# A change to a kernel

A Trainium2 kernel in raw Bass. Each change is traced through the code before it is run; then its result is given, and at the end why.

## The inputs

The reference program's inputs, by name, type and shape:

~~~text
x: float32 [8, 56, 256]
ctx_2048: float32 [8, 1500, 256]
mask_BxS2_bk0: bool [8, 1500]
L0_ffn_router_w: float32 [8, 256]
L0_ffn_down_w: float32 [8, 16, 256]
L0_ffn_up_w: float32 [8, 256, 16]
L1_ffn_router_w: float32 [16, 256]
L1_ffn_w_gate: float32 [16, 256, 176]
L1_ffn_w_up: float32 [16, 256, 176]
L1_ffn_w_down: float32 [16, 176, 256]
L1_ffn_sh_gate: float32 [256, 704]
L1_ffn_sh_up: float32 [256, 704]
L1_ffn_sh_down: float32 [704, 256]
L1_ffn_sh_gate_w: float32 [256, 1]
L2_xattn_Wq: float32 [256, 256]
L2_xattn_bq: float32 [256]
L2_xattn_Wkv: float32 [256, 512]
L2_xattn_bkv: float32 [512]
L2_xattn_Wp: float32 [256, 256]
L2_xattn_bp: float32 [256]
L2_ffn_router_w: float32 [8, 256]
L2_ffn_w1: float32 [8, 256, 64]
L2_ffn_w2: float32 [8, 64, 256]
L2_ffn_w3: float32 [8, 256, 64]
L3_xattn_wq: float32 [256, 2048]
L3_xattn_wk: float32 [256, 512]
L3_xattn_wv: float32 [256, 512]
L3_xattn_wo: float32 [2048, 256]
L3_xattn_wk_ctx: float32 [256, 512]
L3_xattn_wv_ctx: float32 [256, 512]
L3_xattn_q_norm_w: float32 [128]
L3_xattn_k_norm_w: float32 [128]
L3_ffn_gate_w: float32 [256, 16]
L3_ffn_w1: float32 [16, 256, 128]
L3_ffn_w2: float32 [16, 128, 256]
L3_ffn_w3: float32 [16, 256, 128]
L3_ffn_ws1: float32 [256, 256]
L3_ffn_ws2: float32 [256, 256]
L3_ffn_ws3: float32 [256, 256]
~~~

## The kernel

This version passes the check below. Parts that the changes do not touch are left out, as marked.

~~~python
from contextlib import ExitStack
import numpy as np
import concourse.bass as bass
from concourse import mybir
F32 = mybir.dt.float32
F32R = mybir.dt.float32r
BF16 = mybir.dt.bfloat16
FP16 = mybir.dt.float16
U8 = mybir.dt.uint8
U16 = mybir.dt.uint16
ALU = mybir.AluOpType
ACT = mybir.ActivationFunctionType
# ... lines 13 to 17 left out
NT = B * SLOT // 128
TOK = NT * 128
# ... lines 20 to 28 left out
        self.sem, self.base = sem, 0
    def at(self, n):
        return self.base + n
# ... lines 32 to 35 left out
        self.sem, self.n = sem, 0
# ... lines 37 to 44 left out
        core.signals[name] = Signal(core.ctx.enter_context(core.nc.semaphore(name)))
    return core.signals[name]
def open_core(nc, ctx, dram):
    core = Core()
    core.nc, core.ctx, core.dram, core.signals = nc, ctx, dram, {}
    def sb(name, shape, dt):
        return ctx.enter_context(nc.sbuf_tensor(name, shape, dt))
    core.x = sb("x_tok", [128, NT, D], F32)
    core.hn = sb("h_tok", [128, NT, D], F32)
    core.hT = sb("h_dim", [128, KC, TOK], F32)
    core.ident = sb("ident", [128, 128], F32)
    core.ident_b = sb("ident_b", [128, 128], BF16)
    core.halfneg = sb("halfneg", [128, 32], F32)
    core.pick = sb("pick", [128, 2], F32)
    core.dve = Chain(ctx.enter_context(nc.semaphore("dve_step")))
    core.act = Chain(ctx.enter_context(nc.semaphore("act_step")))
    core.pool = Chain(ctx.enter_context(nc.semaphore("pool_step")))
    return core
def stage_start(core):
# ... lines 64 to 66 left out
    with nc.Block() as block:
# ... lines 68 to 82 left out
        def _(dve):
# ... lines 84 to 86 left out
            dve.tensor_copy(core.ident_b[:, :], core.ident[:, :]).then_inc(zeroed.sem, 1)
    loaded.close(16 * (B + 2))
    zeroed.close(3)
def stage_norm(core):
# ... lines 91 to 93 left out
    with ExitStack() as st:
# ... lines 95 to 98 left out
        ps = st.enter_context(nc.psum_tensor(f"ln_ps{normed.base}", [128, KC, TOK], F32))
# ... lines 100 to 135 left out
    sig = {n: signal(core, n) for n in (
        "ctx_loaded", "ctxT_loaded", "mask_loaded", "mask_ready", "ma_scored", "ma_max", "ma_exp",
        "ma_turned", "ma_probs_dve", "ma_probs_act", "ma_read", "ma_added")}
# ... lines 139 to 233 left out
                    for c in range(4 * r, 4 * r + 4):
                        last = pe.transpose(ps[0:CH, t % 2, r, (c % 4) * 128:(c % 4 + 1) * 128],
                                            probs[:, t % 2, c * CH:(c + 1) * CH], core.ident[:, :])
                    last.then_inc(sig["ma_turned"].sem, 1)
                for j in range(2):
                    b = 2 * t + j
                    pe.wait_ge(core.cN_loaded[b % 4].sem, core.cN_loaded[b % 4].at(16 * (b // 4 + 1)))
                if t >= 2:
                    pe.wait_ge(sig["ma_added"].sem, sig["ma_added"].at(t - 1))
                for c in range(NCH):
                    if c == 0:
                        pe.wait_ge(sig["ma_probs_dve"].sem, sig["ma_probs_dve"].at(2 * t + 1))
                    if c == 4:
                        pe.wait_ge(sig["ma_probs_act"].sem, sig["ma_probs_act"].at(t + 1))
                    if c == 8:
                        pe.wait_ge(sig["ma_probs_dve"].sem, sig["ma_probs_dve"].at(2 * t + 2))
                    for j in range(2):
                        b = 2 * t + j
                        last = pe.matmul(po[SLOT * j:SLOT * (j + 1), t % 2, 0:D],
                                         probsT[:, c, SLOT * j:SLOT * (j + 1)], cN[:, b % 4, c, :],
                                         start=(c == 0), stop=(c == NCH - 1))
                last.then_inc(sig["ma_read"].sem, 1)
    sig["mask_loaded"].close(32); sig["mask_ready"].close(2)
    for n, k in (("ma_scored", NT), ("ma_max", NT), ("ma_exp", NT), ("ma_turned", NB * NT), ("ma_probs_dve", 2 * NT),
                 ("ma_probs_act", NT), ("ma_read", NT), ("ma_added", NT)):
        sig[n].close(k)
    for s in core.cN_loaded:
        s.close(32)
def spread(ap, axis, n):
    ap = ap.unsqueeze(axis)
    shape = list(ap.shape)
    shape[axis] = n
    return ap.broadcast_to(shape)
def split3(core, dve, parts, value, rest):
    core.dve.link(dve, dve.tensor_copy(parts[0], value))
    core.dve.link(dve, dve.tensor_tensor(rest, value, parts[0], ALU.subtract))
    core.dve.link(dve, dve.tensor_copy(parts[1], rest))
    core.dve.link(dve, dve.tensor_tensor(rest, rest, parts[1], ALU.subtract))
    core.dve.link(dve, dve.tensor_copy(parts[2], rest))
def stage_experts(core, tag, experts, top, chunks, gated, weighing, low=False, shared=None):
    nc, dram = core.nc, core.dram
    E = experts
    ER = E + (shared == "sigmoid")
    G = E + (shared is not None)
    WID = (2 * KC * 128 if gated else KC * 128) + D
    RING = 4
    names = ("ex_logits", "ex_shift", "ex_exp", "ex_parts", "ex_gatesT", "ex_gates", "ex_consts",
             "ex_cast", "ex_hi", "ex_lo", "ex_h_hi", "ex_hidden", "ex_silu", "ex_used", "ex_act", "ex_down", "ex_router_loaded")
    sig = {n: signal(core, n) for n in names}
    wsig = [signal(core, f"ex_weights_loaded{j}") for j in range(RING)]
    with ExitStack() as st:
        def sb(name, shape, dt):
            return st.enter_context(nc.sbuf_tensor(tag + name, shape, dt))
        rw = sb("rw", [128, KC, ER], F32)
        tri = sb("tri", [128, E, E], F32)
        lg = sb("lg", [128, NT, ER], F32)
        mx = sb("mx", [128, NT], F32)
        sh = sb("sh", [128, NT, ER], F32)
        es = sb("es", [128, NT, E], F32)
        es1 = sb("es1", [128, NT, 1], F32)
        over = sb("over", [128, NT, E, E], F32)
        same = sb("same", [128, NT, E, E], F32)
        rank = sb("rank", [128, NT, E], F32)
        norm = sb("norm", [128, NT], F32)
        gates = sb("gates", [128, NT, G], F32)
        rest = sb("rest", [128, NT, G], F32)
        parts = sb("parts", [128, NT, 3, G], BF16)
        gT = sb("gT", [3 * G, TOK], BF16)
        w = sb("w", [128, RING, WID], F32)
        rep = sb("rep", [3 * G, RING, 128], BF16)
        sg = sb("sg", [128, 2, B * S], F32)
        hid = sb("hid", [128, 2, B * S], BF16 if low else F32)
        a = sb("a", [128, 2, TOK], F32)
        HID = WID - D
        if not low:
            hTp = sb("hTp", [128, 2, KC, TOK], F32R)
            wp = sb("wp", [128, 2, 2, HID], F32R)
        if low:
            hTb = sb("hTb", [128, KC, TOK], BF16)
            wb = sb("wb", [128, 2, 2 * KC * 128 + D], BF16)
# ... lines 314 to 321 stand in the diff
        @block.sync
        def _(sp):
            sp.dma_start(rw[:, :, :], dram[tag + "router"]).then_inc(sig["ex_router_loaded"].sem, 16)
            sp.dma_start(tri[:, :, :], dram[f"tri{E}"]).then_inc(sig["ex_router_loaded"].sem, 16)
            for c in range(chunks):
                if c >= RING:
                    sp.wait_ge(sig["ex_down"].sem, sig["ex_down"].at(c - RING + 1))
                load = wsig[c % RING]
                sp.dma_start(w[:, c % RING, :], dram[tag + "w"][c]).then_inc(load.sem, 16)
                sp.dma_start(rep[:, c % RING, :].bitcast(U16), dram[tag + "rep"][:, c * 128:(c + 1) * 128]).then_inc(load.sem, 16)
        def loaded(eng, c):
            eng.wait_ge(wsig[c % RING].sem, wsig[c % RING].at(32 * (c // RING + 1)))
        @block.vector
        def _(dve):
            link = lambda ins: core.dve.link(dve, ins)
            if low:
                dve.tensor_copy(hTb[:, :, :], core.hT[:, :, :]).then_inc(sig["ex_consts"].sem, 1)
            def w_lo(c):
                if low or c >= chunks:
                    return
                dve.wait_ge(sig["ex_hi"].sem, sig["ex_hi"].at(c + 1))
                dve.tensor_tensor(wp[:, c % 2, 1, :], w[:, c % RING, 0:HID], wp[:, c % 2, 0, :], ALU.subtract)\
                   .then_inc(sig["ex_lo"].sem, 1)
            dve.memset(a[:, :, :], 0.0).then_inc(sig["ex_consts"].sem, 1)
            if not low:
                dve.wait_ge(sig["ex_h_hi"].sem, sig["ex_h_hi"].at(1))
                dve.tensor_tensor(hTp[:, 1, :, :], core.hT[:, :, :], hTp[:, 0, :, :], ALU.subtract)\
                   .then_inc(sig["ex_consts"].sem, 1)
                w_lo(0)
                w_lo(1)
            dve.wait_ge(sig["ex_logits"].sem, sig["ex_logits"].at(1))
            link(dve.tensor_copy(lg[:, :, :], logits))
            link(dve.tensor_reduce(mx[:, :], lg[:, :, 0:E], AX.X, ALU.max))
            if shared == "sigmoid":
                dve.tensor_scalar(sh[:, :, E:ER], lg[:, :, E:ER], -1.0, None, ALU.mult)\
                   .then_inc(sig["ex_shift"].sem, 1)
            dve.tensor_tensor(sh[:, :, 0:E], lg[:, :, 0:E], spread(mx[:, :], 2, E), ALU.subtract)\
               .then_inc(sig["ex_shift"].sem, 1)
            dve.wait_ge(sig["ex_router_loaded"].sem, sig["ex_router_loaded"].at(32))
            mine, other = spread(lg[:, :, 0:E], 3, E), spread(lg[:, :, 0:E], 2, E)
            dve_over = dve.tensor_tensor(over[:, :, :, :], other, mine, ALU.is_gt)
            link(dve_over)
            link(dve.tensor_tensor(same[:, :, :, :], other, mine, ALU.is_equal))
            link(dve.tensor_tensor(same[:, :, :, :], same[:, :, :, :], spread(tri[:, :, :], 1, NT), ALU.mult))
            link(dve.tensor_tensor(over[:, :, :, :], over[:, :, :, :], same[:, :, :, :], ALU.add))
            link(dve.tensor_reduce(rank[:, :, :], over[:, :, :, :], AX.X, ALU.add))
            link(dve.tensor_scalar(rank[:, :, :], rank[:, :, :], float(top), None, ALU.is_lt))
            dve.wait_ge(sig["ex_exp"].sem, sig["ex_exp"].at(1 + (shared == "sigmoid")))
            if weighing == "chosen":
                link(dve.tensor_tensor(es[:, :, :], es[:, :, :], rank[:, :, :], ALU.mult))
            link(dve.tensor_reduce(norm[:, :], es[:, :, :], AX.X, ALU.add))
            link(dve.reciprocal(norm[:, :], norm[:, :]))
            link(dve.tensor_tensor(gates[:, :, 0:E], es[:, :, :], spread(norm[:, :], 2, E), ALU.mult))
            if weighing != "chosen":
                link(dve.tensor_tensor(gates[:, :, 0:E], gates[:, :, 0:E], rank[:, :, :], ALU.mult))
            if weighing == "renormed":
                link(dve.tensor_reduce(norm[:, :], gates[:, :, 0:E], AX.X, ALU.add))
                link(dve.tensor_scalar(norm[:, :], norm[:, :], 1e-9, None, ALU.max))
                link(dve.reciprocal(norm[:, :], norm[:, :]))
                link(dve.tensor_tensor(gates[:, :, 0:E], gates[:, :, 0:E], spread(norm[:, :], 2, E), ALU.mult))
            if shared == "sigmoid":
                link(dve.tensor_scalar(es1[:, :, :], es1[:, :, :], 1.0, None, ALU.add))
                link(dve.reciprocal(gates[:, :, E:G], es1[:, :, :]))
            elif shared == "one":
                link(dve.memset(gates[:, :, E:G], 1.0))
            split3(core, dve, [parts[:, :, n, :] for n in range(3)], gates[:, :, :], rest[:, :, :])
            dve.tensor_copy(rest[:, :, :], gates[:, :, :]).then_inc(sig["ex_parts"].sem, 1)
            dve.wait_ge(sig["ex_gatesT"].sem, sig["ex_gatesT"].at(1))
            dve.tensor_copy(gT[:, :], gps).then_inc(sig["ex_gates"].sem, 1)
            for c in range(chunks):
                if low:
                    loaded(dve, c)
                    if c >= 2:
                        dve.wait_ge(sig["ex_down"].sem, sig["ex_down"].at(c - 1))
                    link(dve.tensor_copy(wb[:, c % 2, :], w[:, c % RING, :]))
                    dve.tensor_copy(wd[:, c % 2, :], wb[:, c % 2, WID - D:WID]).then_inc(sig["ex_cast"].sem, 1)
                dve.wait_ge(sig["ex_silu"].sem, sig["ex_silu"].at(c + 1))
                if gated:
                    link(dve.tensor_tensor(hid[:, c % 2, :], sg[:, c % 2, :], psw[:, c % 2, 1, 0:B * S], ALU.mult))
                if c >= 2:
                    dve.wait_ge(sig["ex_down"].sem, sig["ex_down"].at(c - 1))
                src = hid if gated else sg
                dve.tensor_tensor(tok(a[:, c % 2, :]), src[:, c % 2, :].rearrange("p (b s) -> p b s", s=S),
                                  psw[:, c % 2, 2, 0:B * S].rearrange("p (b s) -> p b s", s=S),
                                  ALU.mult).then_inc(sig["ex_act"].sem, 1)
                w_lo(c + 2)
            dve.wait_ge(sig["ex_down"].sem, sig["ex_down"].at(chunks))
            dve.tensor_tensor(core.x[:, :, :], psy[:, :, :], core.x[:, :, :], ALU.add).then_inc(sig["ex_used"].sem, 1)
        @block.scalar
        def _(act):
            def w_hi(c):
                if low or c >= chunks:
                    return
                loaded(act, c)
                act.activation(wp[:, c % 2, 0, :], w[:, c % RING, 0:HID], ACT.Copy).then_inc(sig["ex_hi"].sem, 1)
            if not low:
                act.activation(hTp[:, 0, :, :], core.hT[:, :, :], ACT.Copy).then_inc(sig["ex_h_hi"].sem, 1)
                w_hi(0)
                w_hi(1)
            act.wait_ge(sig["ex_shift"].sem, sig["ex_shift"].at(1 + (shared == "sigmoid")))
            act.activation(es[:, :, :], sh[:, :, 0:E], ACT.Exp).then_inc(sig["ex_exp"].sem, 1)
            if shared == "sigmoid":
                act.activation(es1[:, :, :], sh[:, :, E:ER], ACT.Exp).then_inc(sig["ex_exp"].sem, 1)
            for c in range(chunks):
                act.wait_ge(sig["ex_hidden"].sem, sig["ex_hidden"].at(c + 1))
                if c >= 2:
                    act.wait_ge(sig["ex_act"].sem, sig["ex_act"].at(c - 1))
                act.activation(sg[:, c % 2, :], psw[:, c % 2, 0, 0:B * S], ACT.Silu).then_inc(sig["ex_silu"].sem, 1)
                w_hi(c + 2)
        @block.tensor
        def _(pe):
            pe.wait_ge(sig["ex_router_loaded"].sem, sig["ex_router_loaded"].at(32))
            for t in range(NT):
                for k in range(KC):
# ... lines 436 to 451 stand in the diff
                    pe.wait_ge(sig["ex_cast"].sem, sig["ex_cast"].at(c + 1))
                else:
                    pe.wait_ge(sig["ex_lo"].sem, sig["ex_lo"].at(c + 1))
                for n in range(2 if gated else 1):
                    passes = [(k, x, y) for k in range(KC) for x, y in (PASSES[:1] if low else PASSES)]
                    for k, x, y in passes:
                        at = (n * KC + k) * 128
# ... lines 459 to 466 stand in the diff
                for t in range(NT):
# ... lines 468 to 477 stand in the diff
                 ("ex_gates", 1), ("ex_consts", 2), ("ex_hi", chunks * (not low)), ("ex_lo", chunks * (not low)),
                 ("ex_h_hi", 1 - low), ("ex_cast", chunks * low), ("ex_hidden", chunks),
                 ("ex_silu", chunks), ("ex_used", 1), ("ex_act", chunks), ("ex_down", chunks),
                 ("ex_router_loaded", 32)):
        sig[n].close(k)
    for j in range(RING):
        wsig[j].close(32 * len(range(j, chunks, RING)))
EXPERTS = {
    "L0": (8, 2, 16, 0), "L1": (16, 4, 176, 704), "L2": (8, 2, 64, 0), "L3": (16, 4, 128, 256)}
def chunks_of(tag):
    e, _, i, s = EXPERTS[tag]
    return -(-(e * i + s) // 128)
H2 = 16
HD2 = D // H2
KEYS = B * M
QC = 4
TQ = B * S
INV127 = 1.0 / 127.0
NC2 = KEYS // CH
HALFK = KEYS // 2
SEG = 500
UN = HALFK // SEG
PART = 3 * HD2
ROWS = PART + 2
KBUF, QBUF = 3, 4
RING = 20
QUADS = NC2 // 4
TILES = 7
GPH = NC2 // 2
SLOTS = (0, 1, 2)
COLS = 2 * UN
AHEAD = 9
BEHIND = 3
VPART = 4
TURNS = "ABAPABABAPABAABAPABABAPABAABAPABABAPABA"
def stage_keys(core):
    nc, dram = core.nc, core.dram
    NG = KEYS // (QC * CH)
    names = ("lin_w", "lin_bias", "made", "copied", "kv_quantised", "turned", "kv_hi", "kv_lo", "kv_v_read",
             "kv_c_hi", "kv_c_lo", "kv_scaled", "kv_rounded")
    sig = {n: signal(core, n) for n in names}
    stored_v = [signal(core, f"v_stored{j}") for j in range(2)]
    stored_k = [signal(core, f"k_stored{j}") for j in range(2)]
    minus_stored = signal(core, "stored_once")
    with ExitStack() as st:
        sb = lambda n, s, d: st.enter_context(nc.sbuf_tensor("kv_" + n, s, d))
        w = sb("w", [128, KC, 2 * D], F32)
        bias = sb("bias", [3, 2 * D], F32)
        b_h = sb("b_h", [3, 2 * D], BF16)
        b_3 = sb("b_3", [128, 2 * D], F32R)
        ones = sb("ones", [128, 128], F32R)
        wp = sb("wp", [128, 2, KC, 2 * D], F32R)
        cp = sb("cp", [128, 2, 2, KC, QC * CH], F32R)
        kv = sb("kv", [CH, 2, QC, 2 * D], F32)
        am = sb("am", [CH, QC * H2], F32)
        sc = sb("sc", [CH, 2, QC * H2], F32)
        rs = sb("rs", [CH, 2, QC * H2], F32)
        k16 = sb("k16", [CH, 2, QC * D], FP16)
        kq = sb("kq", [CH, 2, QC * D], F32)
        kT = sb("kT", [128, 2, 2, KC, QC * CH], F32R)
        va = sb("va", [CH, D], F32)
        minus = sb("minus", [2, HALFK // 10], F32)
        ps = st.enter_context(nc.psum_tensor("kv_ps", [128, 2, 512], F32))
        pt = st.enter_context(nc.psum_tensor("kv_pt", [128, 2, KC, 512], F32))
        queries = Queries(core, st)
        block = st.enter_context(nc.Block())
        heads = lambda ap: ap.rearrange("p (n d) -> p n d", d=HD2)
        def store_k(sp, q):
            sp.wait_ge(sig["kv_lo"].sem, sig["kv_lo"].at(q + 1))
            if q >= 2:
                sp.wait_ge(stored_k[q % 2].sem, stored_k[q % 2].at(64 * (q // 2)))
            n = QC // 2 * CH
            for p in range(2):
                for h in range(KC):
                    sp.dma_start(dram["k_parts"][p, :, h * 128:(h + 1) * 128, q * n:(q + 1) * n].rearrange("a r n -> r a n"),
                                 kT[:, q % 2, p, h, :].rearrange("r (a n) -> r a n", a=2).bitcast(F32))\
                      .then_inc(stored_k[q % 2].sem, 16)
        def keys_hi(act, q):
            act.wait_ge(sig["turned"].sem, sig["turned"].at(q + 1))
            if q >= 2:
# ... lines 558 to 740 left out
    at = SLOT * (h % 2)
# ... lines 742 to 746 left out
class Queries:
    def __init__(self, core, st):
        self.core = core
        nc = core.nc
        names = ("q_w", "q_bias", "q_made", "q_ready", "q_turned", "q_copied", "q_stored")
        self.sig = {n: signal(core, n) for n in names}
# ... lines 753 to 765 left out
        core, sig = self.core, self.sig
# ... lines 767 to 769 left out
        core, sig = self.core, self.sig
# ... lines 771 to 777 left out
        core, sig = self.core, self.sig
# ... lines 779 to 782 left out
        core, sig = self.core, self.sig
# ... lines 784 to 791 left out
        core, sig, q = self.core, self.sig, self.q
# ... lines 793 to 803 left out
    def turned(self, pe):
        core, sig = self.core, self.sig
        pe.wait_ge(sig["q_ready"].sem, sig["q_ready"].at(1))
        for k in range(KC):
            for t in range(NT):
                last = pe.transpose(self.ps[:, k * TOK + t * 128:k * TOK + (t + 1) * 128],
# ... lines 810 to 812 left out
        sig = self.sig
# ... lines 814 to 837 left out
    sem = {n: core.ctx.enter_context(nc.semaphore(n)) for n in names}
# ... lines 839 to 1168 left out
    sig = {n: signal(core, n) for n in names}
# ... lines 1170 to 1300 left out
def stage_grouped_attention(core):
# ... lines 1302 to 1306 left out
    sem = {n: core.ctx.enter_context(nc.semaphore(n)) for n in names}
    scale = HDG ** -0.5
    with ExitStack() as st:
# ... lines 1310 to 1394 left out
        def _(pe):
# ... lines 1396 to 1465 left out
            def products(b, k, chunks):
                m = UNITS * b + 2 * k + 2
                if chunks[0] == 0:
# ... lines 1469 to 1472 left out
                for c in chunks:
# ... lines 1474 to 1476 left out
                if chunks[-1] == NCH:
# ... lines 1478 to 1683 left out
    sig = {n: signal(core, n) for n in ("lin_w", "made", "gi_out")}
# ... lines 1685 to 1720 left out
def build(nc, dram):
    with ExitStack() as ctx:
        core = open_core(nc, ctx, dram)
        core.cT_loaded = [ctx.enter_context(nc.semaphore(f"ctxT_loaded{j}")) for j in range(NT)]
        core.cN_loaded = [Signal(ctx.enter_context(nc.semaphore(f"ctx_loaded{j}"))) for j in range(4)]
# ... lines 1726 to 1747 left out
        def layer5(core):
            stage_norm(core)
            stage_experts(core, "L2", 8, 2, chunks_of("L2"), True, "chosen", low=True)
        with ExitStack() as low:
            core.vmax = low.enter_context(nc.sbuf_tensor("vmax", [128, D], F32))
# ... lines 1753 to 1759 left out
            core.qop = low.enter_context(nc.sbuf_tensor("q_operand", [128, QBUF, TOK], F32R))
            core.kop = low.enter_context(nc.sbuf_tensor("k_operand", [128, KBUF, HALFK], F32R))
            core.kload = [ctx.enter_context(nc.semaphore(f"keys_loaded{j}")) for j in range(2 * KBUF)]
            core.qload = [ctx.enter_context(nc.semaphore(f"queries_loaded{j}")) for j in range(QBUF)]
            core.wp = low.enter_context(nc.sbuf_tensor("p_w", [128, KC, D], F32))
            core.bp = low.enter_context(nc.sbuf_tensor("p_bias", [3, D], F32))
            core.bp_h = low.enter_context(nc.sbuf_tensor("p_b_h", [3, D], BF16))
            core.bp_3 = low.enter_context(nc.sbuf_tensor("p_b_3", [3, D], BF16))
            core.ones_p = low.enter_context(nc.sbuf_tensor("p_ones", [3, 128], BF16))
            core.oT = low.enter_context(nc.sbuf_tensor("p_oT", [128, KC, TOK], F32))
            layer4(core)
        late, late_w = ExitStack(), ExitStack()
        core.qT = late.enter_context(nc.sbuf_tensor("q_heads", [128, B, HG, S], F32))
        core.kT = late.enter_context(nc.sbuf_tensor("own_keys", [128, B, KG, S], F32))
        core.wq, core.wk, core.wv = (late_w.enter_context(nc.sbuf_tensor("L3_" + n, [128, KC, m], F32))
                                     for n, m in (("wq", QW), ("wk", KW), ("wv", KW)))
# ... lines 1776 to 1794 left out
def layouts(i):
# ... lines 1796 to 1803 left out
    def pack(tag, hidden, down):
        n = chunks_of(tag) * 128
        e, _, per, sh = EXPERTS[tag]
        wide = [np.concatenate([h, np.zeros((D, n - h.shape[1]), np.float32)], 1) for h in hidden]
# ... lines 1808 to 1867 left out
~~~

## The check

Each version is built for the chip and then run in the instruction-level simulator with its race detector on. The run must end, and the outputs must be finite and agree with the reference within bounds. A version can fail by a data race, a semaphore race, a deadlock, NaN or inf, wrong values, a read of memory that it has not written, or a refusal by the build. The simulator fills memory that was never written with NaN and refuses most reads of bytes that still belong to an earlier tile.

## Change 1, to the kernel above

~~~diff
--- before.py
+++ after.py
@@ -314,8 +314,8 @@
             wd = sb("wd", [128, 2, D], F32)
         psw = st.enter_context(nc.psum_tensor(tag + "psw", [128, 2, 3, 512], F32))
         psy = st.enter_context(nc.psum_tensor(tag + "psy", [128, NT, D], F32))
-        logits = psw[:, 0, 0, 0:NT * ER].rearrange("p (t e) -> p t e", t=NT)
-        gps = psw[0:3 * G, 1, 0, 0:TOK // 2].bitcast(BF16)
+        logits = psw[:, 0, 2, 0:NT * ER].rearrange("p (t e) -> p t e", t=NT)
+        gps = psw[0:3 * G, 1, 2, 0:TOK // 2].bitcast(BF16)
         block = st.enter_context(nc.Block())
         def tok(ap):
             return ap.rearrange("p (b s) -> p b s", s=SLOT)[:, :, 0:S]
@@ -436,16 +436,8 @@
                     last = pe.matmul(logits[:, t, :], core.hT[:, k, t * 128:(t + 1) * 128], rw[:, k, :],
                                      start=(k == 0), stop=(k == KC - 1))
             last.then_inc(sig["ex_logits"].sem, 1)
-            pe.wait_ge(sig["ex_parts"].sem, sig["ex_parts"].at(1))
-            for t in range(NT):
-                last = pe.transpose(gps[:, t * 128:(t + 1) * 128],
-                                    parts[:, t, :, :].rearrange("p n g -> p (n g)"), core.ident_b[:, :])
-            last.then_inc(sig["ex_gatesT"].sem, 1)
-            pe.wait_ge(sig["ex_consts"].sem, sig["ex_consts"].at(2))
-            def hidden(c):
+            def hidden_of(c):
                 loaded(pe, c)
-                if c == 0:
-                    pe.wait_ge(sig["ex_gates"].sem, sig["ex_gates"].at(1))
                 if c >= 2:
                     pe.wait_ge(sig["ex_act"].sem, sig["ex_act"].at(c - 1))
                 if low:
@@ -459,8 +451,24 @@
                         wt, hT = (wb[:, c % 2, :], hTb) if low else (wp[:, c % 2, x, :], hTp[:, y, :, :])
                         pe.matmul(psw[:, c % 2, n, 0:B * S], wt[:, at:at + 128], tok(hT[:, k, :]),
                                   start=((k, x, y) == passes[0]), stop=((k, x, y) == passes[-1]))
+            def gates_of(c):
+                if c == 0:
+                    pe.wait_ge(sig["ex_gates"].sem, sig["ex_gates"].at(1))
                 pe.matmul(psw[:, c % 2, 2, 0:B * S], rep[:, c % RING, :], tok(gT[:, :]),
                           start=True, stop=True).then_inc(sig["ex_hidden"].sem, 1)
+            if not low:
+                for c in range(min(2, chunks)):
+                    hidden_of(c)
+            pe.wait_ge(sig["ex_parts"].sem, sig["ex_parts"].at(1))
+            for t in range(NT):
+                last = pe.transpose(gps[:, t * 128:(t + 1) * 128],
+                                    parts[:, t, :, :].rearrange("p n g -> p (n g)"), core.ident_b[:, :])
+            last.then_inc(sig["ex_gatesT"].sem, 1)
+            pe.wait_ge(sig["ex_consts"].sem, sig["ex_consts"].at(2))
+            for c in range(min(2, chunks)):
+                if low:
+                    hidden_of(c)
+                gates_of(c)
             def down(c):
                 pe.wait_ge(sig["ex_act"].sem, sig["ex_act"].at(c + 1))
                 wt = wd[:, c % 2, :] if low else w[:, c % RING, WID - D:WID]
@@ -468,10 +476,10 @@
                     last = pe.matmul(psy[:, t, :], a[:, c % 2, t * 128:(t + 1) * 128], wt,
                                      start=(c == 0 and t % 2 == 0), stop=(c == chunks - 1), skip_group_check=True)
                 last.then_inc(sig["ex_down"].sem, 1)
-            hidden(0)
             for c in range(chunks):
-                if c + 1 < chunks:
-                    hidden(c + 1)
+                if 2 <= c + 1 < chunks:
+                    hidden_of(c + 1)
+                    gates_of(c + 1)
                 down(c)
     two = 1 + (shared == "sigmoid")
     for n, k in (("ex_logits", 1), ("ex_shift", two), ("ex_exp", two), ("ex_parts", 1), ("ex_gatesT", 1),
~~~

### Trace

1. The diff in order.
 - Views: `logits` moves from `psw[:, 0, 0]` to `psw[:, 0, 2]`, and `gps` from `psw[0:3 * G, 1, 0]` to `psw[0:3 * G, 1, 2]`.
 - PE, first hunk: the `ex_parts` wait, the transposes and the `ex_consts` wait are taken out from before the hidden products. `hidden` becomes `hidden_of`, without the `ex_gates` wait.
 - PE, second hunk: `gates_of(c)` holds the `ex_gates` wait and the `rep` by `gT` matmul that increments `ex_hidden`. If not low, `hidden_of(0)` and `hidden_of(1)` now run before the transposes. If low, they run after, paired with `gates_of`.
 - Loop: `hidden(0)` is gone, and later chunks start at `c + 1 >= 2`.

2. Bank geometry. `psw` is [128, 2, 3, 512] F32, so each last row is 2048 bytes, one bank, six in all. `logits` takes NT*ER columns of bank (0,2), and `gps` takes TOK // 2 words of bank (1,2) on 3*G partitions. Only the middle indices change, so sizes, dtypes and the transpose's bf16 output keep their form. There is no new allocation.

3. Does the early hidden work collide with the router's PSUM reads? `hidden_of(0)` writes `psw[:, 0, n]` for n = 0, 1, and `hidden_of(1)` writes `psw[:, 1, n]`. DVE meanwhile reads `logits` in (0,2). The Trainium skill's PSUM page places a collision at two engines in the same bank and quadrant; these banks differ. The same page's rule that a `start` clears bits over a whole bank is harmless for the same reason: no hidden group shares a bank with `logits` or `gps`.

4. When are banks (0,2) and (1,2) reused? `gates_of(0)` writes (0,2). The DVE copy of `logits` into `lg` is linked, long before the `ex_parts` increment that PE has waited for. `gates_of(1)` writes (1,2), where `gps` was. DVE reads it in `dve.tensor_copy(gT[:, :], gps).then_inc(sig["ex_gates"].sem, 1)`, and PE waits on that at c == 0 before either gates matmul. Both overwrites are closed, and `start=True` discards the old contents.

5. Moved reads of `hidden_of` if not low. It reads `wp[:, c % 2, 0]`, `wp[:, c % 2, 1]`, `hTp[:, 0]` and `hTp[:, 1]`.
 - `wp` low parts: DVE's `w_lo(c)`, awaited by `ex_lo` at c+1.
 - `wp` high parts: ACT's `w_hi(c)`. DVE waits `ex_hi` at c+1 before that `w_lo`, so `ex_lo` carries it.
 - `hTp[:, 0]`: ACT increments `ex_h_hi`, DVE waits on it before its own work, and `ex_lo` carries it again.
 - `hTp[:, 1]`: DVE's subtract increments `ex_consts`, and the direct wait `ex_consts` at 2 now comes after `hidden_of(0)` and `hidden_of(1)`.

6. Is `hTp[:, 1]` ordered before the early matmuls without that wait? DVE's program is memset `a`, wait `ex_h_hi`, write `hTp[:, 1]`, `w_lo(0)`, `w_lo(1)`. PE waits for `ex_lo` 1, the completion of an instruction after the `hTp[:, 1]` write on the same engine. No semaphore orders the write with `w_lo(0)` directly. The skill's tensor-engine page calls VectorE strict FIFO, and its vector page says that the next op starts after the pipe empties, or earlier if it is not held, while warning that this does not make a same-engine read-after-write safe. The read here is different: PE reads only after the later instruction has completed, and that one's writes follow the first's through the same pipeline. An order of completions follows from that in-order datapath, though no sentence states it outright for VectorE.

7. What does the printed code show on that point? For PE, one increment on `last` covers a run of earlier matmuls. For DVE and ACT, separate increments are counted (`ex_shift` at 2, `ex_exp` at 2, `ex_consts` at 2), which is either care or need. So this access stays the open risk: if a detector credits an increment with its own instruction only, PE's read of `hTp[:, 1]` is a race. The values themselves would be right, since `w_lo(0)` runs after the subtract.

8. Does the reorder deadlock if not low? PE finishes `logits` first, with `ex_logits` incremented. Then `hidden_of(0)` needs the load of chunk 0 and `ex_lo` 1; `hidden_of(1)` needs `ex_lo` 2. `w_lo(0)` and `w_lo(1)` stand before DVE's `ex_logits` wait, and `w_hi(0)` and `w_hi(1)` before ACT's `ex_shift` wait. SP loads chunks 0 to 3 with no `ex_down` wait. Everything is supplied without PE's later work. Then `ex_parts`, the transposes, `ex_gates` and `gates_of(0)` follow in turn.

9. Low path, by hand. `hidden_of(0)` needs `ex_cast` 1, which DVE produces after `ex_gates`; PE has already done the transposes, so it proceeds. `hTb` is covered by `ex_consts` at 2. `gates_of(0)` gives `ex_hidden` 1, ACT gives `ex_silu` 1, DVE gives `ex_act` 1 and casts chunk 1, so `ex_cast` 2 comes for `hidden_of(1)`. No cycle appears.

10. Loop trips. For c = 0, `2 <= 1` is false and only `down(0)` runs. For c = 1, `hidden_of(2)` waits `ex_act` 1 and `ex_lo` 3, then `gates_of(2)`, then `down(1)`. `ex_lo` 3 comes from `w_lo(2)` after DVE's chunk 0, with `w_hi(2)` after ACT's silu 0; neither needs `down(1)`. For the last c only `down(c)` runs. `ex_hidden` still totals chunks. L0 has 8*16/128 = 1 chunk: `min(2, chunks)` gives one hidden and one gates, and `w_lo(1)` returns at once.

11. Write-after-read on reused buffers. `w_hi(2)` writes `wp[:, 0, 0]` after `ex_hidden` 1, which follows `hidden_of(0)` on PE, whose matmuls complete in program order. `w_lo(2)` follows `ex_silu` 1. ACT's silu of chunk 0 reads bank (0,0) while PE writes (1,2), a different bank. `hidden_of(2)` rewrites (0,0) and (0,1) after `ex_act` 1, which follows silu 0 and the linked `hid` product.

12. Weighing. Banks, semaphore totals and progress close on printed lines. The riskiest new access is the early read of `hTp[:, 1]`. It is covered by `pe.wait_ge(sig["ex_lo"].sem, sig["ex_lo"].at(c + 1))` through VectorE's in-order execution rather than by its own semaphore. A pass is the likelier forecast; a data race there is the main alternative.

Verdict before the run: it passes the check (chance of passing: 64 in 100).

### Result

The version passed the check. It also gave the right result on a Trainium2 chip.

## Why change 1 passed

A near version deadlocked:

~~~text
DeadlockException: Deadlock detected!
simulate(): machine quiescent with 24 timeline(s) still parked — deadlock:
  core 0 I-20587: parked on SemWait { wait: SyncWait { sync_type: semaphore, id: 134, ant_name: Some("ex_gatesT"), wait_mode: sem_ge_imm, wait_value: Some(3), wait_reg: None }, receive_overhead_ns: 7 }
  core 0 I-20631: parked on SemWait { wait: SyncWait { sync_type: semaphore, id: 141, ant_name: Some("ex_hidden"), wait_mode: sem_ge_imm, wait_value: Some(30), wait_reg: None }, receive_overhead_ns: 8 }
[cut]
~~~

From that version to this one:

~~~diff
--- before.py
+++ after.py
@@ -457,6 +457,7 @@
                 pe.matmul(psw[:, c % 2, 2, 0:B * S], rep[:, c % RING, :], tok(gT[:, :]),
                           start=True, stop=True).then_inc(sig["ex_hidden"].sem, 1)
-            for c in range(min(2, chunks)):
-                hidden_of(c)
+            if not low:
+                for c in range(min(2, chunks)):
+                    hidden_of(c)
             pe.wait_ge(sig["ex_parts"].sem, sig["ex_parts"].at(1))
             for t in range(NT):
@@ -466,4 +467,6 @@
             pe.wait_ge(sig["ex_consts"].sem, sig["ex_consts"].at(2))
             for c in range(min(2, chunks)):
+                if low:
+                    hidden_of(c)
                 gates_of(c)
             def down(c):
~~~

The easiest place to break it is the low stage (`low=True`, as for "L2"). There `hidden_of(c)` waits for `ex_cast` at c + 1. DVE increments `ex_cast` only inside its chunk loop, after `dve.wait_ge(sig["ex_gatesT"].sem, sig["ex_gatesT"].at(1))`, and PE sends `ex_gatesT` from its transposes. Hidden products put ahead of the transposes would therefore wait on themselves. `if not low:` keeps them behind, and `if low: hidden_of(c)` runs them afterwards.

The pairing with `gates_of(c)` matters too: the cast of chunk 1 follows DVE's wait for `ex_silu` of chunk 0, which needs `ex_hidden` from `gates_of(0)`.

The near version lacked the guard. Its message shows a wait for `ex_gatesT` at 3, likely DVE's in the third expert stage, since each stage closes it at 1. It also shows `ex_hidden` at 30, likely ACT's. "L0" has 1 chunk and "L1" has 28, so 30 is base 29 plus 1, the first chunk of "L2". PE's own wait is not in the shown part of the message; by the code it is likely `ex_cast`.

If not low, `w_lo(0)` and `w_lo(1)` stand before DVE's `ex_logits` wait, so the early products need nothing from PE's later work. The rule, that a wait must not stand ahead of the instruction it depends on in the same queue, comes from the code.

The trace in hindsight. Step 9 decided it: in the low path PE has already done the transposes when `hidden_of(0)` waits for `ex_cast`, and `gates_of(0)` precedes `hidden_of(1)`. Step 8 closed the other path. Step 12 ranked the early read of `hTp[:, 1]` as the riskiest access; the near version's run shows that the place of the low products was the sharper edge. The result settles the doubt of steps 6 and 7 for the checker: it raised no race on that read behind `ex_lo`. The right result on the chip agrees but does not prove the order there.

To carry over. When work on an in-order queue is hoisted ahead of a signal that the same queue sends, follow each hoisted wait to its producer in every mode of the stage, and check that the producer does not itself wait for that signal.
